# FFN phase: two more on-chip batch slots in place of the mean-add buffer, with the mean added in place

A Trainium2 kernel in raw Bass, reviewed for correctness before it was run.

## The reference

~~~python
import numpy as np
import jax
import jax.numpy as jnp
def _softmax(x, axis=-1):
    return jax.nn.softmax(x, axis=axis)
def _gelu(x):
    return jax.nn.gelu(x, approximate=True)
def _silu(x):
    return jax.nn.silu(x)
def _sigmoid(x):
    return jax.nn.sigmoid(x)
def _layernorm(x, axis=-1, eps=1e-05):
    m = jnp.mean(x, axis=axis, keepdims=True)
    v = jnp.var(x, axis=axis, keepdims=True)
    return (x - m) / jnp.sqrt(v + eps)
def _scatter_add(tgt, idx, src, axis=0):
    return tgt.at[idx].add(src)
def _segment_sum(src, seg, n):
    return jax.ops.segment_sum(src, seg, n)
kernel_name = 'mk_xattn_ffn_d1_seqx_r2_f5041a'
def setup_inputs(seed: int=0):
    np.random.seed(seed)
    _w = jnp.asarray
    def _rec_inputs():
        import jax
        import jax.numpy as jnp
        _rk = jax.random.key(seed)
        x = 7.22e-05 + 1 * jax.random.normal(jax.random.fold_in(_rk, 1), (64, 512, 512), jnp.float32)
        _lenS = 512 - jax.random.randint(jax.random.fold_in(_rk, 7), (64,), 0, max(1, 512 // 4) + 1, jnp.int32)
        _lenS2 = 77 - jax.random.randint(jax.random.fold_in(_rk, 8), (64,), 0, max(1, 77 // 4) + 1, jnp.int32)
        _ctx_1024P = jax.random.normal(jax.random.fold_in(_rk, 11), (64, 16, 512), jnp.float32)
        _ctx_1024c = jax.random.dirichlet(jax.random.fold_in(_rk, 511), 0.3 * jnp.ones((16,), jnp.float32), (64, 77))
        _ctx_1024t = jnp.einsum('bsk,bkd->bsd', _ctx_1024c, _ctx_1024P)
        _ctx_1024t = _ctx_1024t * jax.lax.rsqrt(jnp.mean(jnp.square(_ctx_1024t)) + 1e-12) * 0.953939
        ctx_1024 = 4.13588e-05 + 0.999923 * (_ctx_1024t + 0.3 * jax.random.normal(jax.random.fold_in(_rk, 611), (64, 77, 512), jnp.float32))
        return (x, ctx_1024)
    x, ctx_1024 = _rec_inputs()
    def _L0_xattn_setup():
        import jax, jax.numpy as jnp
        import numpy as np
        Q_HEADS, KV_HEADS, DIMS = (16, 4, 512)
        HEAD_DIM = DIMS // Q_HEADS
        GROUPS = Q_HEADS // KV_HEADS
        ROPE_BASE = 10000.0
        def rope(x):
            s, d = (x.shape[-2], x.shape[-1])
            inv_freq = 1.0 / ROPE_BASE ** (jnp.arange(0, d, 2, dtype=jnp.float32) / d)
            ang = jnp.arange(s, dtype=jnp.float32)[:, None] * inv_freq[None, :]
            cos, sin = (jnp.cos(ang), jnp.sin(ang))
            x1, x2 = (x[..., 0::2], x[..., 1::2])
            out = jnp.stack([x1 * cos - x2 * sin, x1 * sin + x2 * cos], axis=-1)
            return out.reshape(x.shape).astype(x.dtype)
        key = jax.random.key(seed)
        k1, k2, k3, k4, k5, k6 = jax.random.split(key, 6)
        B, S, E = (4, 1024, 512)
        q = jax.random.normal(k1, (B, S, E), dtype=jnp.float32)
        kv = jax.random.normal(k2, (B, S, E), dtype=jnp.float32)
        sc = 1.0 / np.sqrt(E)
        Wq = jax.random.normal(k3, (E, Q_HEADS, HEAD_DIM), dtype=jnp.float32) * sc
        Wk = jax.random.normal(k4, (E, KV_HEADS, HEAD_DIM), dtype=jnp.float32) * sc
        Wv = jax.random.normal(k5, (E, KV_HEADS, HEAD_DIM), dtype=jnp.float32) * sc
        Wo = jax.random.normal(k6, (HEAD_DIM, E), dtype=jnp.float32) / np.sqrt(HEAD_DIM)
        return {'q': q, 'kv': kv, 'Wq': Wq, 'Wk': Wk, 'Wv': Wv, 'Wo': Wo}
    _L0_xattn_all = _L0_xattn_setup()
    _L0_xattn_in = {k: v for k, v in _L0_xattn_all.items() if k in ('Wq', 'Wk', 'Wv', 'Wo')}
    del _L0_xattn_all
    def _L0_ffn_setup():
        import jax, jax.numpy as jnp
        import numpy as np
        IN_FEATURES = 512
        OUT_FEATURES = 512
        B, S = (8, 2048)
        key = jax.random.key(seed)
        kx, kw = jax.random.split(key)
        x = jax.random.normal(kx, (B, S, IN_FEATURES), dtype=jnp.float32)
        weight = jax.random.normal(kw, (OUT_FEATURES, IN_FEATURES), dtype=jnp.float32) * 0.1
        bias = jnp.zeros((OUT_FEATURES,), dtype=jnp.float32)
        return {'x': x, 'weight': weight, 'bias': bias}
    _L0_ffn_all = _L0_ffn_setup()
    _L0_ffn_in = {k: v for k, v in _L0_ffn_all.items() if k in ('weight', 'bias')}
    del _L0_ffn_all
    return {'x': x, 'ctx_1024': ctx_1024, 'L0_xattn_Wq': _L0_xattn_in['Wq'], 'L0_xattn_Wk': _L0_xattn_in['Wk'], 'L0_xattn_Wv': _L0_xattn_in['Wv'], 'L0_xattn_Wo': _L0_xattn_in['Wo'], 'L0_ffn_weight': _L0_ffn_in['weight'], 'L0_ffn_bias': _L0_ffn_in['bias']}
def reference(x, ctx_1024, L0_xattn_Wq, L0_xattn_Wk, L0_xattn_Wv, L0_xattn_Wo, L0_ffn_weight, L0_ffn_bias):
    import jax
    import jax.numpy as jnp
    def _L0_xattn_ref(q, kv, Wq, Wk, Wv, Wo):
        import jax, jax.numpy as jnp
        import numpy as np
        Q_HEADS, KV_HEADS, DIMS = (16, 4, 512)
        HEAD_DIM = DIMS // Q_HEADS
        GROUPS = Q_HEADS // KV_HEADS
        ROPE_BASE = 10000.0
        def rope(x):
            s, d = (x.shape[-2], x.shape[-1])
            inv_freq = 1.0 / ROPE_BASE ** (jnp.arange(0, d, 2, dtype=jnp.float32) / d)
            ang = jnp.arange(s, dtype=jnp.float32)[:, None] * inv_freq[None, :]
            cos, sin = (jnp.cos(ang), jnp.sin(ang))
            x1, x2 = (x[..., 0::2], x[..., 1::2])
            out = jnp.stack([x1 * cos - x2 * sin, x1 * sin + x2 * cos], axis=-1)
            return out.reshape(x.shape).astype(x.dtype)
        B, S, E = q.shape
        qh = jnp.einsum('bse,ehd->bshd', q, Wq)
        kh = jnp.einsum('bse,ehd->bshd', kv, Wk)
        vh = jnp.einsum('bse,ehd->bshd', kv, Wv)
        qh = qh.reshape(B, S, KV_HEADS, GROUPS, HEAD_DIM).transpose(0, 3, 2, 1, 4)
        kh = kh.transpose(0, 2, 1, 3)
        vh = vh.transpose(0, 2, 1, 3)
        qh = rope(qh)
        kh = rope(kh)
        scores = jnp.einsum('bghsd,bhad->bhsa', qh, kh)
        attn = jax.nn.softmax(scores / HEAD_DIM ** 0.5, axis=-1)
        out = jnp.einsum('bhsa,bhad->bhsd', attn, vh)
        out = out.mean(axis=1)
        return out @ Wo
    def _L0_ffn_ref(x, weight, bias):
        import jax, jax.numpy as jnp
        import numpy as np
        IN_FEATURES = 512
        OUT_FEATURES = 512
        B, S = (8, 2048)
        w_scale = jnp.mean(jnp.abs(weight))
        q_weight = jnp.sign(weight) * (jnp.abs(weight) > 0.5 * w_scale).astype(weight.dtype)
        i_scale = jnp.max(jnp.abs(x)) / 127.0
        q_input = jnp.clip(jnp.round(x / i_scale), -128.0, 127.0)
        out = jnp.einsum('bsk,ok->bso', q_input, q_weight) * w_scale * i_scale
        out = out + bias
        return out
    x = x + _L0_xattn_ref(_layernorm(x, axis=-1), ctx_1024, L0_xattn_Wq, L0_xattn_Wk, L0_xattn_Wv, L0_xattn_Wo)
    x = x + _L0_ffn_ref(_layernorm(x, axis=-1), L0_ffn_weight, L0_ffn_bias)
    return x
_drawn_inputs = setup_inputs
def setup_inputs(seed=0):
    import zlib
    import numpy as np
    out = dict(_drawn_inputs(seed))
    spreads = {'L0_ffn_bias': (0.0, 0.1)}
    factors = {}
    for name, (base, spread) in spreads.items():
        noise = np.random.default_rng([zlib.crc32(name.encode()), seed]).standard_normal(out[name].shape)
        drawn = base * np.exp(spread * noise) if base else spread * noise
        out[name] = jnp.asarray(drawn.astype(out[name].dtype))
    for name, factor in factors.items():
        out[name] = (out[name] * factor).astype(out[name].dtype)
    return out
~~~

## The kernel before

This version passed the check below.

Parts that the change does not touch are left out, as marked.

~~~python
from contextlib import ExitStack
import numpy as np
import concourse.bass as bass
from concourse import mybir
B, S, E = 64, 512, 512
CTX = 77
HEADS, GROUPS, D = 4, 4, 32
HD = HEADS * D
P = 128
EC = E // P
TPB = S // P
NP_ = B * TPB // 2
NT = B * TPB
SC = HEADS * CTX
VC = D + 2
HALF = P // 2
CHUNKS = 5
STARTS = [min(c * P, 2 * SC - P) for c in range(CHUNKS)]
FIRST_HEAD, HEADS_OF = (0, 1, 3, 4, 5), (3, 3, 2, 3, 3)
CROWS = B * CTX
CT = CROWS // P
CLAST = CROWS - CT * P
XS = 4
UN = 2 * XS
GRP = NP_ // UN
KEPT = 16
KEPT_TURNS = KEPT // XS
SLOTS = KEPT + XS
RING = SLOTS // XS
assert (B - KEPT) % KEPT == 0
ZEROED = 8
BR = 9
KFIRST = 8
CRING = 12
ORING = 8
WC = 2 * HD + HEADS
WQ_SUM, WQ_MEAN, WQ_CENTRE = 9, 14, 16
FW_SUM, FW_MEAN, FW_CUT, FW_TERN = 13, 19, 21, 22
BIAS_ROWS = 17
FW_T = FW_TERN + 4
KV_AHEAD = (14, 20)
X_AHEAD = (28, 32, 35, 38)
PROJ, ROPE, SCORE, VALUE, HEAD, RESID, STAT, RSTD = range(8)
BACK = RSTD - SCORE
EPS = 1e-5
MAGIC = float(12582912 + 0x6600)
HALF_OFFSET = 1536.0
ROPE_BASE = 10000.0
def segments():
    out = []
    for c, start in enumerate(STARTS):
        for n in range(2 * HEADS):
            lo, hi = max(c * P, CTX * n), min(c * P + P, CTX * (n + 1))
            if lo < hi:
                assert FIRST_HEAD[c] <= n < FIRST_HEAD[c] + HEADS_OF[c]
                out.append((c, lo - start, hi - lo, n - FIRST_HEAD[c], n % HEADS, lo - CTX * n))
    return out
def build(nc, x, ctx_in, wq, wk, wv, wo, fw, fb, ident_d, qcos_d, qsin_d, kcos_d, ksin_d, out):
    F32, F32R = mybir.dt.float32, mybir.dt.float32r
    F16, BF16 = mybir.dt.float16, mybir.dt.bfloat16
    ALU, ACT, AX = mybir.AluOpType, mybir.ActivationFunctionType, mybir.AxisListType
    SEGS = segments()
    K_DMAS, V_DMAS = HEADS, len(SEGS)
    xv = x.rearrange("b (p t) e -> b p t e", p=P)
    ov = out.rearrange("b (p t) e -> b p t e", p=P)
    ctx_rows = ctx_in.rearrange("b s e -> (b s) e")
    stack = ExitStack()
    with stack:
        def sb(name, shape, dt=F32):
            return stack.enter_context(nc.sbuf_tensor(name, shape, dt))
        def sem(name):
            return stack.enter_context(nc.semaphore(name))
        k_scr = nc.dram_tensor("k_scr", (P, CROWS), F32, kind="Internal").ap()
        v_scr = nc.dram_tensor("v_scr", (CROWS, HEADS, VC), F32, kind="Internal").ap()
        v_pairs = v_scr.rearrange("(c n a) h d -> c a n h d", n=2, a=CTX)
        with nc.sbuf_tensor("wkv_parts", [P, 2, EC, WC], F32R) as wkv_r, \
                nc.sbuf_tensor("cT_parts", [P, 2, 2, EC, P], F32R) as cT_parts:
            pass
        PARTS = 2 * EC * WC + 2 * 2 * EC * P
        x1_sb = sb("x1_sb", [P, SLOTS * TPB * E])
        x_sb = x1_sb[:, KEPT * TPB * E:].rearrange("p (k t e) -> p k t e", k=XS, t=TPB)
        with nc.sbuf_tensor("qm_sb", [P, 2, 2, E], F32) as qm_sb, \
                nc.sbuf_tensor("q16T_sb", [P, 2 * TPB, EC, P], F16) as q16T_sb, \
                nc.sbuf_tensor("u_sb", [P, 2, TPB, E], F32) as u_sb, \
                nc.sbuf_tensor("st_a", [P, NT], F32) as st_sb:
            pass
        st_a = st_sb[:, :]
        xT_sb = sb("xT_sb", [P, 2, EC, P])
        q_sb = sb("q_sb", [P, 2 * HD])
        qa_sb = sb("qa_sb", [P, 2 * HD])
        qb_sb = sb("qb_sb", [P, 2 * HD])
        qr_sb = sb("qr_sb", [P, 2 * HD])
        qT_sb = sb("qT_sb", [P, 2 * P])
        e_sb = sb("e_sb", [P, 2, SC])
        pT_sb = sb("pT_sb", [P, CHUNKS, P])
        pv_sb = sb("pv_sb", [P, 2, HEADS, VC])
        pw_sb = sb("pw_sb", [P, 2, HEADS, D + 1])
        pw2_sb = sb("pw2_sb", [P, 2, 2, D + 1])
        o_sb = sb("o_sb", [P, 2, D + 1])
        os_sb = sb("os_sb", [P, 2, 2, D], F32R)
        oT_sb = sb("oT_sb", [P, P], F32R)
        sq_sb = sb("sq_sb", [P, E], BF16)
        k_blk = sb("k_blk", [P, 2, 2, SC // 2])
        v_blk = sb("v_blk", [P, 2, CHUNKS, 2, max(HEADS_OF), VC])
        qcos = sb("qcos", [P, TPB, D])
        qsin = sb("qsin", [P, TPB, D])
        wqs = sb("wqs", [P, EC, HD])
        wst = sb("wst", [P, 2, E], F32R)
        bn_sb = sb("bn_sb", [P, 2, 2, 6])
        mv_sb = sb("mv_sb", [P, UN, 2, 3])
        ve_sb = sb("ve_sb", [P, 2, 2, 2])
        rs_flat = sb("rs_sb", [P, (NP_ + BACK) * 4])
        rs_sb = rs_flat[:, :].rearrange("p (j t n) -> p j t n", t=2, n=2)
        mx_sb = sb("mx_sb", [P, 2, 2, HEADS // 2])
        rinv_sb = sb("rinv_sb", [P, 2, HEADS])
        mhalf = sb("mhalf", [P, 2, 2])
        eps_sb = sb("eps_sb", [P, 2, 2])
        amax = sb("amax", [P, NT])
        mean1 = sb("mean1", [P, NT])
        cols = sb("cols", [P, 8])
        row_sb = sb("row_sb", [1, P + 2])
        ident = sb("ident", [P, P])
# ... lines 123 to 130 left out
        def early(*shape):
            n = int(np.prod(shape))
            v = x1_sb[:, at[0]:at[0] + n]
            at[0] += n
            names = "abcd"[:len(shape)]
# ... lines 136 to 164 left out
        w16 = early(EC, E // 2).bitcast(F16)
        assert at[0] <= KEPT * TPB * E
        xT_ps, y_ps, sc_ps, pT_ps = (
            stack.enter_context(nc.psum_tensor(n, [P, 2, 512], F32)) for n in ("xT_ps", "y_ps", "sc_ps", "pT_ps"))
        bank = [ps[:, n, :] for ps in (xT_ps, y_ps, sc_ps, pT_ps) for n in range(2)]
        def rows_of(ps, at0, n):
            return ps[:, :, at0:at0 + n * HALF].rearrange("p h (c r) -> p c h r", c=n)
        def scores():
            return sc_ps[:, :, 0:SC].rearrange("p n (h a) -> p n h a", a=CTX)
        ident_in, ktable_in, krest_in, qtable_in = (
            sem(n) for n in ("ident_in", "ktable_in", "krest_in", "qtable_in"))
        wq_in, wkv_in, wo_in, wo_rest_in, fw_in, fb_in = (
            sem(n) for n in ("wq_in", "wkv_in", "wo_in", "wo_rest_in", "fw_in", "fb_in"))
        c_in = [sem(f"c_in{n}") for n in range(CRING)]
        k_out = [sem(f"k_out{n}") for n in range(ORING)]
        v_out = [sem(f"v_out{n}") for n in range(ORING)]
        x_in = [sem(f"x_in{n}") for n in range(UN)]
        k_in = [sem(f"k_in{n}") for n in range(2)]
        v_in = [sem(f"v_in{n}") for n in range(2)]
        x1_out = [sem(f"x1_out{n}") for n in range(XS)]
        x1_in = [sem(f"x1_in{n}") for n in range(XS)]
        y_out = [sem(f"y_out{n}") for n in range(XS)]
        zeroed = sem("zeroed")
        prep = sem("prep")
        wo_ready, fsum_ready, fsum_done, f_tern = (
            sem(n) for n in ("wo_ready", "fsum_ready", "fsum_done", "f_tern"))
        fT_done, fT_copied = sem("fT_done"), sem("fT_copied")
        cT_done, cT_copied, kv_done, kr_ready, v_copied, kT_done, kT_copied = (
            sem(n) for n in ("cT_done", "cT_copied", "kv_done", "kr_ready", "v_copied",
                             "kT_done", "kT_copied"))
        k_copied, k_mul = sem("k_copied"), sem("k_mul")
        whi_ready, wlo_ready, wvb_ready, clo_ready = (
            sem(n) for n in ("whi_ready", "wlo_ready", "wvb_ready", "clo_ready"))
        rs_ready = sem("rs_ready")
        xT_done, xT_copied, q_done, q_copied = (
            sem(n) for n in ("xT_done", "xT_copied", "q_done", "q_copied"))
        rope_mul, qr_ready, qT_done, qT_copied = (
            sem(n) for n in ("rope_mul", "qr_ready", "qT_done", "qT_copied"))
        sc_done, mx_ready, sub_done, exp_done_t = (
            sem(n) for n in ("sc_done", "mx_ready", "sub_done", "exp_done_t"))
        pT_done, pT_copied, pv_done, pv_copied = (
            sem(n) for n in ("pT_done", "pT_copied", "pv_done", "pv_copied"))
        rinv_ready, o_part, o_ready, os_ready, wq_mean, wq_centred = (
            sem(n) for n in ("rinv_ready", "o_part", "o_ready", "os_ready", "wq_mean", "wq_centred"))
        wq_summed = sem("wq_summed")
        oT_done, oT_copied, y_done, added_t, sq_done, amax_done = (
            sem(n) for n in ("oT_done", "oT_copied", "y_done", "added_t", "sq_done", "amax_done"))
        bn_step, mv_ready, mean_ready = sem("bn_step"), sem("mv_ready"), sem("mean_ready")
        mid, var_ready, scale_T, scale_row, scale_B, scale_ready, bias_ready = (
            sem(n) for n in ("mid", "var_ready", "scale_T", "scale_row", "scale_B",
                             "scale_ready", "bias_ready"))
        quant_01, quant_23, qT2_done, qT2_copied, ffn_half, ffn_done, mean_added, sum_done_t = (
            sem(n) for n in ("quant_01", "quant_23", "qT2_done", "qT2_copied", "ffn_half", "ffn_done", "mean_added", "sum_done_t"))
        def at_least(eng, s, n):
            if isinstance(n, int) and n <= 0:
                return
            eng.wait_ge(s, n)
        def steps(eng, step):
            for k in range(UN):
                step(k, k, 0)
            with eng.Fori(1, GRP) as g:
                for k in range(UN):
                    step(g * UN + k, k, g)
            step(NP_, 0, GRP)
        def late(j):
            return j, j % UN, j // UN
        def stage(i, k, g, lag):
            if isinstance(i, int) and not 0 <= i - lag < NP_:
                return None
            return i - lag, (k - lag) % UN, g + (k - lag) // UN
        def x1_at(kj, gj, t=None):
            off = (gj % KEPT_TURNS) * (UN * 2 * E) + kj * 2 * E
            if t is None:
                return x1_sb[:, bass.ds(off, 2 * E)]
            return x1_sb[:, bass.ds(off + t * E, E)]
        def x1_turn(g, k):
            return (g % RING) * (XS * TPB * E) + k * TPB * E
        def stat_of(a, j, t, back):
            return a[:, bass.ds((j - KEPT if back else j + B - KEPT) * TPB + t, 1)]
        def rs2_of(j, t, back):
            return rs_flat[:, bass.ds(((j - KEPT if back else j + B - KEPT) * TPB + t) * 2 + 4 * BACK + 1, 1)]
        def wv_cols(part):
            return wkv_r[:, part, :, HD:WC].rearrange("p c (h d) -> p c h d", h=HEADS)
        def wv_part(part):
            return wv_cols(part)[:, :, :, 0:D]
        def wv_mean(part):
            return wv_cols(part)[:, :, :, D]
        block = stack.enter_context(nc.Block())
        @block.sync
        def _(sp):
            sp.dma_start(wkv[:, :, 0, :], wk.rearrange("(c p) n -> p c n", p=P)).then_inc(wkv_in, 16)
            for n in range(CRING):
# ... lines 257 to 282 left out
            def k_fetch(c, n, heads):
                sp.wait_ge(sc_done, 4 * c - 4)
                k_step(c, n, heads)
            def v_fetch(c, n, segs):
# ... lines 287 to 291 left out
            for j in range(CT + 3):
# ... lines 293 to 312 left out
                elif j == 11:
                    sp.dma_start(fbias, fb.unsqueeze(0).broadcast_to([BR, E])).then_inc(fb_in, 16)
                    sp.dma_start(qcos[:, :, :], qcos_d).then_inc(qtable_in, 16)
                    sp.dma_start(qsin[:, :, :], qsin_d).then_inc(qtable_in, 16)
                elif j in X_AHEAD:
                    x_load(X_AHEAD.index(j))
# ... lines 319 to 339 left out
            def store_x1(b, k, g):
                sp.dma_start(ov[bass.ds(b, 1)].rearrange("b p t e -> p (b t e)"),
                             x1_sb[:, bass.ds((g % KEPT_TURNS) * (XS * TPB * E) + k * TPB * E, TPB * E)])\
                  .then_inc(x1_out[k], 16)
            def kv_fetch(b, k, g):
                c, n = g * (XS // 2) + k // 2, k // 2
                if k % 2 == 0:
                    v_fetch(c, n, SEGS[:6])
                    k_fetch(c, n, (2, 3))
                else:
                    v_step(c, n, SEGS[6:])
                    if not isinstance(b, int) or b + 1 < B:
                        k_fetch(c + 1, 1 - n, (0, 1))
            k_fetch(2, 0, (0, 1))
            with sp.Fori(1, (B - KEPT) // XS + 1) as g:
                for k in range(XS):
                    batch_step(g * XS + k, k, g)
                    kv_fetch(g * XS + k, k, g)
            for b in range(B - KEPT + XS, B):
                batch_step(b, b % XS, b // XS, store=False)
                kv_fetch(b, b % XS, b // XS)
            def result_out(g, k, b):
                sp.wait_ge(sum_done_t, (g * XS + k) * TPB + TPB)
                sp.dma_start(ov[bass.ds(b, 1)].rearrange("b p t e -> p (b t e)"),
                             x1_sb[:, bass.ds(x1_turn(g, k), TPB * E)]).then_inc(y_out[k], 16)
            def x1_back(g, k):
                sp.wait_ge(y_out[k], (g - RING) * 16 + 16)
                sp.dma_start(x1_sb[:, bass.ds(x1_turn(g, k), TPB * E)],
                             ov[bass.ds(g * XS + k - KEPT, 1)].rearrange("b p t e -> p (b t e)"))\
                  .then_inc(x1_in[k], 16)
            for k in range(XS):
                sp.wait_ge(x1_out[k], 16 * KEPT_TURNS + 16 * ((B - KEPT) // XS))
            def two_out(g, k, first):
                for n in range(2):
                    result_out(g, k + n, (g * XS + k + n) - KEPT + (B if first else 0))
            def two_back(j, n):
                for m in range(2):
                    x1_back(j + (n + m) // XS, (n + m) % XS)
            for k in range(XS):
                sp.wait_ge(added_t, 4 * (B - XS + k) + 4)
                sp.dma_start(x1_sb[:, (KEPT + k) * TPB * E:(KEPT + k + 1) * TPB * E],
                             ov[k].rearrange("p t e -> p (t e)")).then_inc(x1_in[k], 16)
            for j in range(0, KEPT, 2):
                two_out(j // XS, j % XS, True)
                n = j - 2 + SLOTS
                if j >= 2:
                    two_back(n // XS, n % XS)
            FULL = (B - SLOTS + 2) // XS
            with sp.Fori(KEPT_TURNS, FULL) as g:
                for k in range(0, XS, 2):
                    two_out(g, k, False)
                    two_back(g + (k - 2) // XS + RING, (k - 2) % XS)
            for j in range(FULL * XS, B, 2):
                two_out(j // XS, j % XS, False)
                n = j - 2 + SLOTS
                if n < B:
                    two_back(n // XS, n % XS)
            for k in range(XS):
                sp.wait_ge(y_out[k], 16 * (B // XS))
        @block.gpsimd
        def _(pool):
            pool.memset(ones_sb[:, :], 1.0).then_inc(zeroed, 1)
            pool.memset(v_sb[:, :, :, D + 1:D + 2], 1.0).then_inc(zeroed, 1)
            pool.memset(k_blk[:, :, :, :], 0.0).then_inc(zeroed, 1)
            pool.memset(v_blk[:, :, :, :, :, :], 0.0).then_inc(zeroed, 1)
            pool.memset(mhalf[:, :, :], -0.5).then_inc(zeroed, 1)
            pool.memset(eps_sb[:, :, :], EPS).then_inc(zeroed, 1)
# ... lines 407 to 409 left out
            def swapped(ap):
                return ap.rearrange("p (a b) -> p a b", b=2)[:, :, ::-1]
            def ctx_step(j, n, rows=P):
                pool.wait_ge(k_copied, j + 1)
                at_least(pool, kr_ready, j - 1)
                for table, dst in ((kcos, ka_sb), (ksin, kb_sb)):
                    row = table[0:rows, bass.ds(j, 1), :]
                    pool.tensor_tensor(dst[0:rows, n, :].rearrange("p (h d) -> p h d", h=HEADS),
                                       ks_sb[0:rows, n, :].rearrange("p (h d) -> p h d", h=HEADS),
                                       row.broadcast_to([rows, HEADS, D]), ALU.mult).then_inc(k_mul, 1)
                at_least(pool, kT_done, j - 1)
                pool.wait_ge(k_mul, 2 * j + 2)
# ... lines 422 to 430 left out
            def turned(j, kj, table, dst):
                half = slice(2 * (kj % 2), 2 * (kj % 2) + 2)
                pool.tensor_tensor(dst[:, :].rearrange("p (t h d) -> p t h d", t=2, h=HEADS),
                                   q_sb[:, :].rearrange("p (t h d) -> p t h d", t=2, h=HEADS),
                                   table[:, half, :].unsqueeze(2).broadcast_to([P, 2, HEADS, D]),
                                   ALU.mult).then_inc(rope_mul, 1)
            def rope_first(j, kj, gj):
                at_least(pool, qr_ready, j)
                pool.wait_ge(q_copied, j + 1)
                turned(j, kj, qcos, qa_sb)
            def rope_sum(j, kj, gj):
                at_least(pool, qT_done, j)
                pool.wait_ge(rope_mul, 2 * j + 2)
                pool.tensor_tensor(qr_sb[:, :].rearrange("p (a b) -> p a b", b=2),
                                   qa_sb[:, :].rearrange("p (a b) -> p a b", b=2),
                                   swapped(qb_sb[:, :]), ALU.add).then_inc(qr_ready, 1)
            def var_eps(js, ks, at, score, rstd):
                if score:
# ... lines 449 to 457 left out
            def head_parts(j, kj, gj):
                pool.wait_ge(rinv_ready, j + 1)
                pool.tensor_tensor(pw_sb[:, :, :, :].rearrange("p t h d -> p (t h) d"),
                                   pv_sb[:, :, :, 0:D + 1].rearrange("p t h d -> p (t h) d"),
                                   rinv_sb[:, :, :].rearrange("p t h -> p (t h)").unsqueeze(2)
                                   .broadcast_to([P, 2 * HEADS, D + 1]), ALU.mult).then_inc(o_part, 1)
            def head_pairs(j, kj, gj):
                pool.wait_ge(o_part, 2 * j + 1)
# ... lines 466 to 520 left out
        def _(act):
            act.dma_start(wkv[:, :, 1, :], wv.rearrange("(c p) n -> p c n", p=P)).then_inc(wkv_in, 16)
            act.dma_start(wo4[0:D, :], wo).then_inc(wo_in, 16)
            act.wait_ge(wkv_in, 32)
            act.activation(wkv_r[:, 0, :, 0:HD], wkv[:, :, 0, :], ACT.Copy).then_inc(whi_ready, 1)
            act.activation(wv_part(0), wv_raw, ACT.Copy).then_inc(whi_ready, 1)
            def ctx_step(j, m, rows=P):
# ... lines 528 to 532 left out
            def ctx_late(j, rows=P):
                m, n = j % 2, j % ORING
                act.wait_ge(kv_done, j + 1)
                at_least(act, k_mul, 2 * (j - 1))
                act.activation(ks_sb[0:rows, m, :], bank[2 + m][0:rows, 0:HD], ACT.Copy).then_inc(k_copied, 1)
                at_least(act, v_out[n], 16 * (j // ORING))
                act.activation(v_sb[0:rows, n, :, 0:D + 1],
# ... lines 540 to 561 left out
            def values_copy(j, kj, gj):
                act.wait_ge(pv_done, j + 1)
                at_least(act, o_part, 2 * j)
                act.activation(pv_sb[:, :, :, :].rearrange("p t h d -> p (t h d)"),
                               bank[6][:, 0:2 * HEADS * VC], ACT.Copy).then_inc(pv_copied, 1)
            def queries_copy(j, kj, gj, resid):
                act.wait_ge(qT_done, j + 1)
# ... lines 569 to 583 left out
            def weights_copy(j, kj, gj):
                act.wait_ge(pT_done, j + 1)
                at_least(act, pv_done, j)
                act.activation(pT_sb[:, :, :].rearrange("p c (h r) -> p c h r", h=2),
                               rows_of(pT_ps, 0, CHUNKS), ACT.Copy).then_inc(pT_copied, 1)
            def exponential(j, kj, gj):
                act.wait_ge(rs_ready, j + 1)
                act.wait_ge(sub_done, j + 1)
                for t in range(2):
                    act.activation(e_sb[:, t, :], e_sb[:, t, :], ACT.Exp,
                                   scale=rs_sb[:, bass.ds(j, 1), t, 0]).then_inc(exp_done_t, 1)
            def step(i, k, g):
                proj, rope, score, value, head, resid, stat, rstd = (stage(i, k, g, lag) for lag in range(RSTD + 1))
# ... lines 597 to 619 left out
                if proj:
                    j, kj, gj = proj
                    act.wait_ge(q_done, j + 1)
                    at_least(act, rope_mul, 2 * j)
                    act.activation(q_sb[:, :], bank[0][:, 0:2 * HD], ACT.Copy).then_inc(q_copied, 1)
            steps(act, step)
            last = NP_ - 1
# ... lines 627 to 647 left out
            act.wait_ge(scale_ready, 1)
            act.wait_ge(mean_ready, NP_)
            def quantise(g, k, back, ts=(0, 1)):
                j = g * XS + k
                if back:
                    act.wait_ge(x1_in[k], (g - KEPT_TURNS) * 16 + 16)
                at_least(act, qT2_done, 2 * j - 1)
                for t in ts:
                    act.activation(qm_sb[:, 0, t, :], x1_sb[:, bass.ds(x1_turn(g, k) + t * E, E)], ACT.Copy,
                                   bias=MAGIC, scale=rs2_of(j, t, back)).then_inc(quant_01, 1)
            def quantise_2(g, k, back):
                j = g * XS + k
                at_least(act, qT2_done, 2 * j)
                act.activation(qm_sb[:, 1, 0, :], x1_sb[:, bass.ds(x1_turn(g, k) + 2 * E, E)], ACT.Copy,
                               bias=MAGIC, scale=rs2_of(j, 2, back)).then_inc(quant_23, 1)
            def add_mean(g, k, ts, back):
                j = g * XS + k
                for t in ts:
                    at_least(act, sum_done_t, 4 * (j - 2) + t + 1)
                    act.activation(u_sb[:, k % 2, t, :], x1_sb[:, bass.ds(x1_turn(g, k) + t * E, E)], ACT.Identity,
                                   bias=stat_of(mean1, j, t, back)).then_inc(mean_added, 1)
            def turn(g, k, back):
                j = g * XS + k
                left = B - j if isinstance(j, int) else B
                mean_back = not isinstance(j, int) or j + 1 >= KEPT
                if left > 2:
                    quantise(g + (k + 2) // XS, (k + 2) % XS, back)
                if left > 1:
                    add_mean(g + (k + 1) // XS, (k + 1) % XS, (0, 1), mean_back)
                if left > 2:
                    quantise_2(g + (k + 2) // XS, (k + 2) % XS, back)
                if left > 1:
                    add_mean(g + (k + 1) // XS, (k + 1) % XS, (2, 3), mean_back)
            quantise(0, 0, False, (0,))
            quantise_2(0, 0, False)
            quantise(0, 1, False)
            quantise_2(0, 1, False)
            add_mean(0, 0, range(TPB), False)
            for j in range(KEPT):
                turn(j // XS, j % XS, j + 2 >= KEPT)
            with act.Fori(KEPT_TURNS, B // XS - 1) as g:
                for k in range(XS):
                    turn(g, k, True)
# ... lines 691 to 693 left out
        def _(dve):
            done = [0]
            def then(ins):
                done[0] += 1
                ins.then_inc(prep, 1)
                dve.wait_ge(prep, done[0])
            def low_ctx(j, m, rows=P):
                dve.wait_ge(cT_copied, j + 1)
# ... lines 702 to 707 left out
            dve.wait_ge(ident_in, 16)
            dve.tensor_scalar(wo_t[0:D, 0:D], ident[0:D, 0:D], wo_m[0:D, 0:1], None, ALU.mult).then_inc(wo_ready, 1)
            dve.wait_ge(fsum_done, 1)
            then(dve.tensor_copy(wbar[:, :], bank[6][:, 0:D]))
# ... lines 712 to 731 left out
            for j in range(CT + 3):
# ... lines 733 to 741 left out
                if FW_SUM <= j < FW_SUM + EC:
# ... lines 743 to 746 left out
                    if c == EC - 1:
                        dve.tensor_reduce(cols[:, 0:1], fsum4, AX.X, ALU.add).then_inc(fsum_ready, 1)
                if j == WQ_CENTRE:
                    dve.wait_ge(wq_mean, 1)
# ... lines 751 to 772 left out
                if j == FW_CUT:
                    dve.wait_ge(fsum_done, 2)
                    then(dve.tensor_scalar(cols[:, 1:2], bank[6][:, HD:HD + 1], 1.0 / (E * E), None, ALU.mult))
                    dve.tensor_scalar(cols[:, 2:3], cols[:, 1:2], 0.5, None, ALU.mult).then_inc(prep, 1)
                    done[0] += 1
                    then(dve.tensor_scalar(cols[:, 3:4], cols[:, 1:2], -0.5, None, ALU.mult))
# ... lines 779 to 790 left out
            def largest_score(j, kj, gj):
                at_least(dve, pT_done, j)
                dve.wait_ge(sc_done, j + 1)
                dve.tensor_reduce(mx_sb[:, :, :, :].rearrange("p n t h -> p n (t h)"), scores(),
                                  AX.X, ALU.max).then_inc(mx_ready, 1)
# ... lines 796 to 814 left out
            def step(i, k, g):
# ... lines 816 to 818 left out
                if rope:
                    j, kj, gj = rope
                    dve.bn_stats(bn_sb[:, kj % 2, 1, :], x_sb[:, kj // 2, 2 * (kj % 2) + 1, :]).then_inc(bn_step, 1)
                    dve.wait_ge(bn_step, 2 * j + 2)
                if score:
# ... lines 824 to 830 left out
                if proj:
                    j, kj, gj = proj
                    dve.wait_ge(x_in[kj], gj * 16 + 16)
                    dve.bn_stats(bn_sb[:, kj % 2, 0, :], x_sb[:, kj // 2, 2 * (kj % 2), :]).then_inc(bn_step, 1)
                if resid:
                    add_rows(*resid)
# ... lines 837 to 855 left out
            def mids(ins):
                done[0] += 1
                ins.then_inc(mid, 1)
                dve.wait_ge(mid, done[0])
            dve.wait_ge(amax_done, NP_)
            dve.wait_ge(rs_ready, NP_ + BACK)
            rs2_all = rs_sb[:, BACK:NP_ + BACK, :, 1]
            mids(dve.tensor_tensor(st_a.rearrange("p (a t) -> p a t", t=2),
                                   amax[:, :].rearrange("p (a t) -> p a t", t=2), rs2_all, ALU.mult))
            dve.tensor_reduce(cols[:, 2:3], st_a, AX.X, ALU.max).then_inc(scale_T, 1)
            dve.wait_ge(scale_row, 1)
            dve.tensor_reduce(row_sb[0:1, 0:1], bank[0][0:1, 0:P], AX.X, ALU.max).then_inc(scale_B, 1)
            dve.wait_ge(scale_row, 2)
            mids(dve.tensor_scalar(cols[:, 4:5], bank[1][:, 0:1], 1.0 / 127.0, None, ALU.mult))
            dve.tensor_tensor(cols[:, 6:7], cols[:, 1:2], cols[:, 4:5], ALU.mult).then_inc(mid, 1)
            done[0] += 1
            mids(dve.reciprocal(cols[:, 5:6], cols[:, 4:5]))
            dve.tensor_scalar(cols[:, 6:7], cols[:, 6:7], 1e-30, None, ALU.max).then_inc(mid, 1)
            done[0] += 1
            dve.tensor_scalar(rs2_all, rs2_all, cols[:, 5:6], None, ALU.mult).then_inc(scale_ready, 1)
            dve.wait_ge(mid, done[0])
            def bias_rows():
                a, a1, a2, part, row = (cols[0:BR, 3:4], rcol[:, 6:7], rcol[:, 7:8], a16[:, :], rcol[:, 3:4])
                mids(dve.reciprocal(a, cols[0:BR, 6:7]))
                mids(dve.tensor_copy(part, a))
                mids(dve.tensor_tensor(a1, a, part, ALU.subtract))
                mids(dve.tensor_scalar(row, part, rcol[:, 0:1], None, ALU.mult))
                mids(dve.tensor_copy(part, a1))
                mids(dve.tensor_tensor(a2, a1, part, ALU.subtract))
                mids(dve.scalar_tensor_tensor(out=row, in0=part, scalar=rcol[:, 1:2], in1=row,
                                              op0=ALU.mult, op1=ALU.add))
                mids(dve.scalar_tensor_tensor(out=row, in0=a2, scalar=rcol[:, 2:3], in1=row,
                                              op0=ALU.mult, op1=ALU.add))
                mids(dve.tensor_scalar(bones[0:BR, :], ones_sb[0:BR, :], row, None, ALU.mult))
                dve.tensor_copy(brow[HALF:HALF + BR, :], brow[0:BR, :])
                dve.tensor_copy(bones[HALF:HALF + BR, :], bones[0:BR, :]).then_inc(bias_ready, 1)
            def unoffset(j, m, par):
                dve.wait_ge(qT2_done, 2 * j + m + 1)
                ps = (xT_ps, y_ps)[m]
                dve.tensor_scalar(q16T_sb[:, 4 * par + 2 * m:4 * par + 2 * m + 2, :, :].rearrange("p t c (n r) -> p (t c) n r", n=2),
                                  ps[:, :, 0:E // 2].bitcast(F16).rearrange("p n (b r) -> p b n r", r=HALF),
                                  -HALF_OFFSET, None, ALU.add).then_inc(qT2_copied, 1)
            def add(g, k, t):
                j = g * XS + k
                dve.wait_ge(mean_added, 4 * j + t + 1)
                if t % 2 == 0:
                    dve.wait_ge(ffn_done, 2 * j + t // 2 + 1)
                dve.scalar_tensor_tensor(out=x1_sb[:, bass.ds(x1_turn(g, k) + t * E, E)], in0=bank[4 + t][:, :],
                                         scalar=cols[:, 6:7], in1=u_sb[:, k % 2, t, :], op0=ALU.mult,
                                         op1=ALU.add).then_inc(sum_done_t, 1)
            def quantise(g, k, back, t=3):
                j = g * XS + k
                if back:
                    dve.wait_ge(x1_in[k], (g - KEPT_TURNS) * 16 + 16)
                at_least(dve, qT2_done, 2 * j)
                dve.tensor_scalar(qm_sb[:, t // 2, 1, :], x1_sb[:, bass.ds(x1_turn(g, k) + t * E, E)],
                                  rs2_of(j, t, back), MAGIC, ALU.mult, ALU.add)\
                   .then_inc(quant_23 if t == 3 else quant_01, 1)
            def turn(g, k, back):
                j = g * XS + k
                left = B - j if isinstance(j, int) else B
                for m in range(2):
                    if left > 1:
                        unoffset(j + 1, m, (k + 1) % 2)
                    if m == 1 and left > 2:
                        quantise(g + (k + 2) // XS, (k + 2) % XS, back)
                    for t in range(2):
                        add(g, k, 2 * m + t)
# ... lines 924 to 938 left out
        def _(pe):
# ... lines 940 to 965 left out
            pe.wait_ge(wo_ready, 1)
            pe.matmul(bank[6][:, 0:D], ones_sb[0:D, :], wo_t[0:D, 0:D], start=True, stop=True).then_inc(fsum_done, 1)
            ctx_T(1)
            pe.wait_ge(whi_ready, 2)
# ... lines 970 to 1023 left out
            def turn_weights(j, kj, gj):
# ... lines 1025 to 1027 left out
                for c, start in enumerate(STARTS):
                    last = halves(pT_ps, c * HALF, both[:, start:start + P])
                last.then_inc(pT_done, 1)
            def score_products(j, kj, gj, resid):
                slot, par = kj // 4, kj // 2 % 2
# ... lines 1033 to 1037 left out
                for t in range(2):
                    for n in range(2):
                        lo, hi, w = n * HALF, (n + 1) * HALF, SC // 2
                        last = pe.matmul(sc_ps[:, n, t * w:(t + 1) * w], qT_sb[lo:hi, t * P:(t + 1) * P],
                                         k_blk[lo:hi, slot, par, :], start=True, stop=True)
                last.then_inc(sc_done, 1)
            def output_products(j, kj, gj):
                at_least(pe, added_t, 2 * j)
# ... lines 1046 to 1062 left out
            def step(i, k, g):
# ... lines 1064 to 1090 left out
                if proj:
                    j, kj, gj = proj
                    pe.wait_ge(xT_copied, j + 1)
                    for t in range(2):
                        for c in range(EC):
                            last = pe.matmul(bank[0][:, t * HD:(t + 1) * HD], xT_sb[:, t, c, :], wqs[:, c, :],
                                             start=c == 0, stop=c == EC - 1)
                    last.then_inc(q_done, 1)
                if value:
                    value_products(*value)
# ... lines 1101 to 1105 left out
            score_products(*late(last), None)
            pe.wait_ge(q_copied, NP_)
            turn_heads(*late(last - 3), xT_ps, 0)
            value_products(*late(last - 1))
# ... lines 1110 to 1117 left out
            pe.wait_ge(scale_T, 1)
            pe.matmul(bank[0][0:1, 0:P], cols[:, 2:3], ident[:, :], start=True, stop=True).then_inc(scale_row, 1)
            pe.wait_ge(scale_B, 1)
            pe.matmul(bank[1][:, 0:1], ones_sb[0:1, :], row_sb[0:1, 0:1], start=True, stop=True)\
# ... lines 1122 to 1125 left out
            def q_T(j, m):
                at_least(pe, qT2_copied, 2 * j + m - 1)
                held(quant_23 if m else quant_01, 2 * j + 2, q23_count if m else q01_count, 2)
                for t in range(2):
                    for c in range(EC):
                        for n in range(2):
                            lo, hi, at0 = n * HALF, (n + 1) * HALF, (t * EC + c) * HALF // 2
                            q16 = qm_sb[lo:hi, m, t, c * P:(c + 1) * P].bitcast(F16)
                            last = pe.transpose(bank[2 * m + n][:, at0:at0 + HALF // 2].bitcast(F16), q16[:, ::2],
                                                ident16[lo:hi, lo:hi])
                last.then_inc(qT2_done, 1)
            def ffn(j, par, m, second):
                if second:
                    pe.wait_ge(ffn_half, 4 * j + 2 * m + 2)
                else:
                    at_least(pe, sum_done_t, 4 * j + 2 * m - 2)
                    pe.wait_ge(qT2_copied, 2 * j + m + 1)
                for c in range(EC):
                    for n in range(2):
# ... lines 1145 to 1147 left out
                        if c == EC - 1 and not second:
                            last.then_inc(ffn_half, 1)
                if second:
                    if isinstance(j, int) and j == 0:
                        pe.wait_ge(bias_ready, 1)
                    for n in range(2):
                        rows, t = slice(n * HALF, (n + 1) * HALF), 2 * m + (n ^ second)
                        last = pe.matmul(bank[4 + t][:, :], bones[rows, :], brow[rows, :], start=False, stop=True)
                    last.then_inc(ffn_done, 1)
            q_T(0, 0)
            q_T(0, 1)
# ... lines 1159 to 1169 left out
def kernel(**inputs):
# ... lines 1171 to 1197 left out
    aps = [nc.dram_tensor(n, a.shape, mybir.dt.from_np(a.dtype), kind="ExternalInput").ap()
           for n, a in arrays.items()]
    out = nc.dram_tensor("out_y", (B, S, E), mybir.dt.float32, kind="ExternalOutput").ap()
# ... lines 1201 to 1204 left out
~~~

## The change

The FFN phase keeps 22 batches of x1 on chip instead of 20. It frees the 16 KiB per partition of `u_sb` by adding the mean back in place in the x1 row. The two extra slots lie over attention buffers that go idle before the phase ends, so `first_back` can fetch batches 20 and 21 while the last residual adds still run. The ring index becomes `(g * XS + k) % SLOTS`, new waits on `quant_01` and `quant_23` order the in-place add against the quantise reads, and new semaphores order it against the final sum.

~~~diff
--- before.py
+++ after.py
@@ -24,10 +24,10 @@
 UN = 2 * XS
 GRP = NP_ // UN
 KEPT = 16
 KEPT_TURNS = KEPT // XS
-SLOTS = KEPT + XS
-RING = SLOTS // XS
+MORE = 2
+SLOTS = KEPT + XS + MORE
 assert (B - KEPT) % KEPT == 0
 ZEROED = 8
 BR = 9
 KFIRST = 8
@@ -76,22 +76,26 @@
         with nc.sbuf_tensor("wkv_parts", [P, 2, EC, WC], F32R) as wkv_r, \
                 nc.sbuf_tensor("cT_parts", [P, 2, 2, EC, P], F32R) as cT_parts:
             pass
         PARTS = 2 * EC * WC + 2 * 2 * EC * P
-        x1_sb = sb("x1_sb", [P, SLOTS * TPB * E])
-        x_sb = x1_sb[:, KEPT * TPB * E:].rearrange("p (k t e) -> p k t e", k=XS, t=TPB)
-        with nc.sbuf_tensor("qm_sb", [P, 2, 2, E], F32) as qm_sb, \
+        with nc.sbuf_tensor("x1_sb", [P, SLOTS * TPB * E], F32) as x1_sb, \
+                nc.sbuf_tensor("qm_sb", [P, 2, 2, E], F32) as qm_sb, \
                 nc.sbuf_tensor("q16T_sb", [P, 2 * TPB, EC, P], F16) as q16T_sb, \
-                nc.sbuf_tensor("u_sb", [P, 2, TPB, E], F32) as u_sb, \
                 nc.sbuf_tensor("st_a", [P, NT], F32) as st_sb:
             pass
+        sb("x1_both", [P, (KEPT + XS) * TPB * E])
+        x_sb = x1_sb[:, KEPT * TPB * E:(KEPT + XS) * TPB * E].rearrange("p (k t e) -> p k t e", k=XS, t=TPB)
         st_a = st_sb[:, :]
         xT_sb = sb("xT_sb", [P, 2, EC, P])
         q_sb = sb("q_sb", [P, 2 * HD])
         qa_sb = sb("qa_sb", [P, 2 * HD])
         qb_sb = sb("qb_sb", [P, 2 * HD])
         qr_sb = sb("qr_sb", [P, 2 * HD])
         qT_sb = sb("qT_sb", [P, 2 * P])
+        wqs = sb("wqs", [P, EC, HD])
+        qcos = sb("qcos", [P, TPB, D])
+        qsin = sb("qsin", [P, TPB, D])
+        k_blk = sb("k_blk", [P, 2, 2, SC // 2])
         e_sb = sb("e_sb", [P, 2, SC])
         pT_sb = sb("pT_sb", [P, CHUNKS, P])
         pv_sb = sb("pv_sb", [P, 2, HEADS, VC])
         pw_sb = sb("pw_sb", [P, 2, HEADS, D + 1])
@@ -99,13 +103,9 @@
         o_sb = sb("o_sb", [P, 2, D + 1])
         os_sb = sb("os_sb", [P, 2, 2, D], F32R)
         oT_sb = sb("oT_sb", [P, P], F32R)
         sq_sb = sb("sq_sb", [P, E], BF16)
-        k_blk = sb("k_blk", [P, 2, 2, SC // 2])
         v_blk = sb("v_blk", [P, 2, CHUNKS, 2, max(HEADS_OF), VC])
-        qcos = sb("qcos", [P, TPB, D])
-        qsin = sb("qsin", [P, TPB, D])
-        wqs = sb("wqs", [P, EC, HD])
         wst = sb("wst", [P, 2, E], F32R)
         bn_sb = sb("bn_sb", [P, 2, 2, 6])
         mv_sb = sb("mv_sb", [P, UN, 2, 3])
         ve_sb = sb("ve_sb", [P, 2, 2, 2])
@@ -182,8 +182,9 @@
         k_in = [sem(f"k_in{n}") for n in range(2)]
         v_in = [sem(f"v_in{n}") for n in range(2)]
         x1_out = [sem(f"x1_out{n}") for n in range(XS)]
         x1_in = [sem(f"x1_in{n}") for n in range(XS)]
+        x1_more = [sem(f"x1_more{n}") for n in range(MORE)]
         y_out = [sem(f"y_out{n}") for n in range(XS)]
         zeroed = sem("zeroed")
         prep = sem("prep")
         wo_ready, fsum_ready, fsum_done, f_tern = (
@@ -212,10 +213,11 @@
         bn_step, mv_ready, mean_ready = sem("bn_step"), sem("mv_ready"), sem("mean_ready")
         mid, var_ready, scale_T, scale_row, scale_B, scale_ready, bias_ready = (
             sem(n) for n in ("mid", "var_ready", "scale_T", "scale_row", "scale_B",
                              "scale_ready", "bias_ready"))
-        quant_01, quant_23, qT2_done, qT2_copied, ffn_half, ffn_done, mean_added, sum_done_t = (
-            sem(n) for n in ("quant_01", "quant_23", "qT2_done", "qT2_copied", "ffn_half", "ffn_done", "mean_added", "sum_done_t"))
+        quant_01, quant_23, qT2_done, qT2_copied, ffn_half, ffn_done, mean_01, mean_23, sum_done_t = (
+            sem(n) for n in ("quant_01", "quant_23", "qT2_done", "qT2_copied", "ffn_half", "ffn_done", "mean_01",
+                             "mean_23", "sum_done_t"))
         def at_least(eng, s, n):
             if isinstance(n, int) and n <= 0:
                 return
             eng.wait_ge(s, n)
@@ -237,9 +239,9 @@
             if t is None:
                 return x1_sb[:, bass.ds(off, 2 * E)]
             return x1_sb[:, bass.ds(off + t * E, E)]
         def x1_turn(g, k):
-            return (g % RING) * (XS * TPB * E) + k * TPB * E
+            return ((g * XS + k) % SLOTS) * (TPB * E)
         def stat_of(a, j, t, back):
             return a[:, bass.ds((j - KEPT if back else j + B - KEPT) * TPB + t, 1)]
         def rs2_of(j, t, back):
             return rs_flat[:, bass.ds(((j - KEPT if back else j + B - KEPT) * TPB + t) * 2 + 4 * BACK + 1, 1)]
@@ -362,9 +364,10 @@
                 sp.wait_ge(sum_done_t, (g * XS + k) * TPB + TPB)
                 sp.dma_start(ov[bass.ds(b, 1)].rearrange("b p t e -> p (b t e)"),
                              x1_sb[:, bass.ds(x1_turn(g, k), TPB * E)]).then_inc(y_out[k], 16)
             def x1_back(g, k):
-                sp.wait_ge(y_out[k], (g - RING) * 16 + 16)
+                ago, back = (SLOTS - k + XS - 1) // XS, (k - SLOTS) % XS
+                sp.wait_ge(y_out[back], (g - ago) * 16 + 16)
                 sp.dma_start(x1_sb[:, bass.ds(x1_turn(g, k), TPB * E)],
                              ov[bass.ds(g * XS + k - KEPT, 1)].rearrange("b p t e -> p (b t e)"))\
                   .then_inc(x1_in[k], 16)
             for k in range(XS):
@@ -374,22 +377,36 @@
                     result_out(g, k + n, (g * XS + k + n) - KEPT + (B if first else 0))
             def two_back(j, n):
                 for m in range(2):
                     x1_back(j + (n + m) // XS, (n + m) % XS)
+            def first_back(j, done):
+                sp.dma_start(x1_sb[:, j * TPB * E:(j + 1) * TPB * E],
+                             ov[j - KEPT].rearrange("p t e -> p (t e)")).then_inc(done, 16)
             for k in range(XS):
+                if k == XS - 1:
+                    sp.wait_ge(q_done, NP_)
+                    sp.wait_ge(qr_ready, NP_)
+                    sp.wait_ge(sc_done, NP_)
+                    sp.wait_ge(pT_done, NP_)
+                    for n in range(MORE):
+                        first_back(KEPT + XS + n, x1_more[n])
                 sp.wait_ge(added_t, 4 * (B - XS + k) + 4)
-                sp.dma_start(x1_sb[:, (KEPT + k) * TPB * E:(KEPT + k + 1) * TPB * E],
-                             ov[k].rearrange("p t e -> p (t e)")).then_inc(x1_in[k], 16)
+                first_back(KEPT + k, x1_in[k])
+            for n in range(MORE):
+                sp.wait_ge(x1_in[n], 16)
+                sp.wait_ge(x1_more[n], 16)
+                sp.sem_inc(x1_in[n], 16)
             for j in range(0, KEPT, 2):
                 two_out(j // XS, j % XS, True)
                 n = j - 2 + SLOTS
                 if j >= 2:
                     two_back(n // XS, n % XS)
             FULL = (B - SLOTS + 2) // XS
+            assert FULL * XS == B - SLOTS + 2
             with sp.Fori(KEPT_TURNS, FULL) as g:
                 for k in range(0, XS, 2):
                     two_out(g, k, False)
-                    two_back(g + (k - 2) // XS + RING, (k - 2) % XS)
+                    two_back(g + (k - 2 + SLOTS) // XS, (k - 2 + SLOTS) % XS)
             for j in range(FULL * XS, B, 2):
                 two_out(j // XS, j % XS, False)
                 n = j - 2 + SLOTS
                 if n < B:
@@ -662,11 +679,12 @@
                                bias=MAGIC, scale=rs2_of(j, 2, back)).then_inc(quant_23, 1)
             def add_mean(g, k, ts, back):
                 j = g * XS + k
                 for t in ts:
-                    at_least(act, sum_done_t, 4 * (j - 2) + t + 1)
-                    act.activation(u_sb[:, k % 2, t, :], x1_sb[:, bass.ds(x1_turn(g, k) + t * E, E)], ACT.Identity,
-                                   bias=stat_of(mean1, j, t, back)).then_inc(mean_added, 1)
+                    act.wait_ge(quant_23 if t >= 2 else quant_01, 2 * j + t % 2 + 1)
+                    row = x1_sb[:, bass.ds(x1_turn(g, k) + t * E, E)]
+                    act.activation(row, row, ACT.Identity, bias=stat_of(mean1, j, t, back))\
+                       .then_inc(mean_23 if t >= 2 else mean_01, 1)
             def turn(g, k, back):
                 j = g * XS + k
                 left = B - j if isinstance(j, int) else B
                 mean_back = not isinstance(j, int) or j + 1 >= KEPT
@@ -896,13 +914,13 @@
                                   ps[:, :, 0:E // 2].bitcast(F16).rearrange("p n (b r) -> p b n r", r=HALF),
                                   -HALF_OFFSET, None, ALU.add).then_inc(qT2_copied, 1)
             def add(g, k, t):
                 j = g * XS + k
-                dve.wait_ge(mean_added, 4 * j + t + 1)
+                dve.wait_ge(mean_23 if t >= 2 else mean_01, 2 * j + t % 2 + 1)
                 if t % 2 == 0:
                     dve.wait_ge(ffn_done, 2 * j + t // 2 + 1)
-                dve.scalar_tensor_tensor(out=x1_sb[:, bass.ds(x1_turn(g, k) + t * E, E)], in0=bank[4 + t][:, :],
-                                         scalar=cols[:, 6:7], in1=u_sb[:, k % 2, t, :], op0=ALU.mult,
+                row = x1_sb[:, bass.ds(x1_turn(g, k) + t * E, E)]
+                dve.scalar_tensor_tensor(out=row, in0=bank[4 + t][:, :], scalar=cols[:, 6:7], in1=row, op0=ALU.mult,
                                          op1=ALU.add).then_inc(sum_done_t, 1)
             def quantise(g, k, back, t=3):
                 j = g * XS + k
                 if back:
~~~

## The check

The check is the build for the chip, then a run in the instruction-level simulator with its race detector on. The run must end, and the outputs must be finite and agree with the reference within bounds. The ways it can end:

A. it passes
B. a data race: two accesses to the same memory (SBUF, PSUM or DRAM) that nothing orders, a PSUM bank conflict among them
C. a semaphore race: a wait that different increments can meet, or an increment or clear that is not ordered with a wait and can change what the wait sees
D. deadlock or hang: instructions wait on each other for ever, whether the build finds the cycle, the simulator stops, or the run times out
E. NaN or inf turns up in an output or on the way
F. wrong values: finite, but they differ from the reference by more than the check allows
G. a read of memory that was never written or still holds another tile's data, or an access out of bounds
H. the build refuses the kernel: no space, an operand or instruction that the hardware rules do not allow, or a check of the builder such as low-precision accumulation
I. the chip stops the program with an error

## The review, before the run

**Layout.** Offsets are bytes past the 20 slots of `x1_both`.
- The extra slots cover 0–16384. They lie over `xT_sb`, `q_sb`, `qa_sb`, `qb_sb`, `qr_sb`, `qT_sb`, `wqs`, `qcos`, `qsin`, `k_blk` (12288–14752) and the head of `e_sb` (14752–17216). `pT_sb` starts past the end.
- `qm_sb`, `q16T_sb` and `st_sb` follow and end at 33 KiB, as before. This overlay still ends 193 KiB past the start of `x1_both`.
- `qm_sb` and `q16T_sb` now cover `pT_sb` through `v_blk`, but they are first written after the scale chain (`amax_done`, `rs_ready`, `scale_ready`), when attention is over.
- `x_sb` is now bounded to slots 16–19.

**Early fetch into the extra slots.**
- `q_done` NP_ closes `xT_sb` and `wqs`.
- `qr_ready` NP_ follows `rope_mul`, so it closes `q_sb`, `qa_sb`, `qb_sb` and both tables.
- `sc_done` NP_ closes `qT_sb` and `k_blk`, and through the query copy also `qr_sb`.
- `pT_done` NP_ closes `e_sb`.
- The DRAM rows ov[4] and ov[5] are covered by the earlier `x1_out` waits.

**Ring arithmetic.**
- In `x1_back`, k=0..3 gives ago 6,6,5,5 and back 2,3,0,1. In each case 4(g−ago)+back = j−22.
- The prologue fetches 22–35. The loop runs g=4..10 and fetches 36–63. FULL is 11, and 44 = 64−22+2.
- Each `y_out` wait concerns the newest store on that semaphore.

**x1_in.** Batches 16–19 give 16 each. Batches 20 and 21 use `x1_more`, and `sp.sem_inc(x1_in[n], 16)` follows both waits. So `(g - KEPT_TURNS) * 16 + 16` stays exact and ends at 192.

**In-place rows.**
- Same-shape ACT and DVE updates are fine, and the numerics do not change.
- `mean_01` and `mean_23` each have one producer, ACT in order, so the waits in `add` are exact.
- For j<63, ACT has already passed a `qT2_done` wait that follows both quantise reads of that half of j. `quantise_2` for j+1 waits for 2(j+1), and PE reached that only after `quant_23` ≥ 2j+2. The data order therefore holds.

**Least trusted place: the new wait in `add_mean`**, `act.wait_ge(quant_23 if t >= 2 else quant_01, 2 * j + t % 2 + 1)`.
- `quant_23` has two producers. ACT increments it for t=2 in `quantise_2`, and DVE increments it for t=3 in `quantise`. Both wait for `qT2_done` ≥ 2j, and nothing orders one against the other.
- PE's old wait at 2j+2 needs both increments. The new wait for t=2 is at 2j+1, which either increment can meet.
- `quant_01` has the same shape at j=0: ACT does t=0, and DVE appears to do t=1, while ACT waits for 1.
- In most turns `qT2_done` already makes the wait redundant. The last batch has no such cover, because `turn` for j=62 skips `quantise` and `quantise_2`.
- ACT's last known point there is `qT2_done` ≥ 126, which is 126 counts of `quant_23`. It then waits for 127 before overwriting row 2 of batch 63.
- Both the 64th ACT increment and the 64th DVE increment are outstanding, and either makes 127. If DVE's arrives first, the wait does not show that ACT's own quantise has finished.
- ACT's queue is in order, so values should survive on silicon. A checker that asks which increments a wait stands for has two answers. The wait needed 2j+2.
- The kernel elsewhere waits on its own engine's semaphores (`mids`, and `qr_ready` on Pool), so program order alone does not seem to satisfy the checker.

**Other risks.** The modulus by 22 replaces a modulus by 5, which built, though there are more distinct index values per loop body. No wait exceeds its total count, and no cyclic wait was found. What remains uncertain is whether the detector credits the transitive and same-engine order.

Chances: A 37%, B 8%, C 45%, D 2%, E 1%, F 3%, G 1%, H 3%, I 0%.

Forecast: C

## The result

The version failed with a semaphore race.

~~~text
SemaphoreRace: Activation (I-3888) waits for semaphore $226 quant_23 >= 127, which can be met by Activation (I-3878) (incremented it to 127) and also by DVE (I-5268) (incremented it to 128): on hardware the wait may pass after either.
~~~

## The repair

A later version passed the same check. Against the failing version:

~~~diff
--- before.py
+++ after.py
@@ -208,20 +208,20 @@
         rinv_ready, o_part, o_ready, os_ready, wq_mean, wq_centred = (
             sem(n) for n in ("rinv_ready", "o_part", "o_ready", "os_ready", "wq_mean", "wq_centred"))
         wq_summed = sem("wq_summed")
         oT_done, oT_copied, y_done, added_t, sq_done, amax_done = (
             sem(n) for n in ("oT_done", "oT_copied", "y_done", "added_t", "sq_done", "amax_done"))
         bn_step, mv_ready, mean_ready = sem("bn_step"), sem("mv_ready"), sem("mean_ready")
         mid, var_ready, scale_T, scale_row, scale_B, scale_ready, bias_ready = (
             sem(n) for n in ("mid", "var_ready", "scale_T", "scale_row", "scale_B",
                              "scale_ready", "bias_ready"))
-        quant_01, quant_23, qT2_done, qT2_copied, ffn_half, ffn_done, mean_01, mean_23, sum_done_t = (
-            sem(n) for n in ("quant_01", "quant_23", "qT2_done", "qT2_copied", "ffn_half", "ffn_done", "mean_01",
+        quant_first, quant_01, quant_2, quant_3, qT2_done, qT2_copied, ffn_half, ffn_done, mean_01, mean_23, sum_done_t = (
+            sem(n) for n in ("quant_first", "quant_01", "quant_2", "quant_3", "qT2_done", "qT2_copied", "ffn_half", "ffn_done", "mean_01",
                              "mean_23", "sum_done_t"))
         def at_least(eng, s, n):
             if isinstance(n, int) and n <= 0:
                 return
             eng.wait_ge(s, n)
         def steps(eng, step):
             for k in range(UN):
                 step(k, k, 0)
             with eng.Fori(1, GRP) as g:
@@ -670,23 +670,26 @@
                     act.wait_ge(x1_in[k], (g - KEPT_TURNS) * 16 + 16)
                 at_least(act, qT2_done, 2 * j - 1)
                 for t in ts:
                     act.activation(qm_sb[:, 0, t, :], x1_sb[:, bass.ds(x1_turn(g, k) + t * E, E)], ACT.Copy,
                                    bias=MAGIC, scale=rs2_of(j, t, back)).then_inc(quant_01, 1)
             def quantise_2(g, k, back):
                 j = g * XS + k
                 at_least(act, qT2_done, 2 * j)
                 act.activation(qm_sb[:, 1, 0, :], x1_sb[:, bass.ds(x1_turn(g, k) + 2 * E, E)], ACT.Copy,
-                               bias=MAGIC, scale=rs2_of(j, 2, back)).then_inc(quant_23, 1)
+                               bias=MAGIC, scale=rs2_of(j, 2, back)).then_inc(quant_2, 1)
             def add_mean(g, k, ts, back):
                 j = g * XS + k
                 for t in ts:
-                    act.wait_ge(quant_23 if t >= 2 else quant_01, 2 * j + t % 2 + 1)
+                    if t == 3:
+                        act.wait_ge(quant_3, j + 1)
+                    elif t == 1 and isinstance(j, int) and j == 0:
+                        act.wait_ge(quant_first, 1)
                     row = x1_sb[:, bass.ds(x1_turn(g, k) + t * E, E)]
                     act.activation(row, row, ACT.Identity, bias=stat_of(mean1, j, t, back))\
                        .then_inc(mean_23 if t >= 2 else mean_01, 1)
             def turn(g, k, back):
                 j = g * XS + k
                 left = B - j if isinstance(j, int) else B
                 mean_back = not isinstance(j, int) or j + 1 >= KEPT
                 if left > 2:
                     quantise(g + (k + 2) // XS, (k + 2) % XS, back)
@@ -922,19 +925,19 @@
                 dve.scalar_tensor_tensor(out=row, in0=bank[4 + t][:, :], scalar=cols[:, 6:7], in1=row, op0=ALU.mult,
                                          op1=ALU.add).then_inc(sum_done_t, 1)
             def quantise(g, k, back, t=3):
                 j = g * XS + k
                 if back:
                     dve.wait_ge(x1_in[k], (g - KEPT_TURNS) * 16 + 16)
                 at_least(dve, qT2_done, 2 * j)
                 dve.tensor_scalar(qm_sb[:, t // 2, 1, :], x1_sb[:, bass.ds(x1_turn(g, k) + t * E, E)],
                                   rs2_of(j, t, back), MAGIC, ALU.mult, ALU.add)\
-                   .then_inc(quant_23 if t == 3 else quant_01, 1)
+                   .then_inc(quant_3 if t == 3 else quant_first, 1)
             def turn(g, k, back):
                 j = g * XS + k
                 left = B - j if isinstance(j, int) else B
                 for m in range(2):
                     if left > 1:
                         unoffset(j + 1, m, (k + 1) % 2)
                     if m == 1 and left > 2:
                         quantise(g + (k + 2) // XS, (k + 2) % XS, back)
                     for t in range(2):
@@ -1133,23 +1136,29 @@
             for j in (last - 1, last):
                 turn_heads(*late(j), xT_ps, 0)
                 output_products(*late(j))
             pe.wait_ge(scale_T, 1)
             pe.matmul(bank[0][0:1, 0:P], cols[:, 2:3], ident[:, :], start=True, stop=True).then_inc(scale_row, 1)
             pe.wait_ge(scale_B, 1)
             pe.matmul(bank[1][:, 0:1], ones_sb[0:1, :], row_sb[0:1, 0:1], start=True, stop=True)\
               .then_inc(scale_row, 1)
             q01_count, q23_count = pe.alloc_register("q01_count"), pe.alloc_register("q23_count")
-            pe.reg_mov(q01_count, 6)
-            pe.reg_mov(q23_count, 6)
+            pe.reg_mov(q01_count, 5)
+            pe.reg_mov(q23_count, 3)
             def q_T(j, m):
                 at_least(pe, qT2_copied, 2 * j + m - 1)
-                held(quant_23 if m else quant_01, 2 * j + 2, q23_count if m else q01_count, 2)
+                if isinstance(j, int) and j == 0 and m == 0:
+                    pe.wait_ge(quant_first, 1)
+                if m == 0:
+                    held(quant_01, 2 * j + 1, q01_count, 2)
+                else:
+                    held(quant_2, j + 1, q23_count, 0)
+                    held(quant_3, j + 1, q23_count, 1)
                 for t in range(2):
                     for c in range(EC):
                         for n in range(2):
                             lo, hi, at0 = n * HALF, (n + 1) * HALF, (t * EC + c) * HALF // 2
                             q16 = qm_sb[lo:hi, m, t, c * P:(c + 1) * P].bitcast(F16)
                             last = pe.transpose(bank[2 * m + n][:, at0:at0 + HALF // 2].bitcast(F16), q16[:, ::2],
                                                 ident16[lo:hi, lo:hi])
                 last.then_inc(qT2_done, 1)
             def ffn(j, par, m, second):
~~~

## Why

**The fault.** The change makes `add_mean` write its sum over the x1 row, so the row must not be overwritten before it has been quantised. For that the change adds `act.wait_ge(quant_23 if t >= 2 else quant_01, 2 * j + t % 2 + 1)`. For rows 2 and 3 the semaphore is `quant_23`, which two engines increment once per batch. ACT does so for t=2 in `quantise_2`, and DVE for t=3 in its `quantise`. The threshold treats the first count of a batch as ACT's and the second as DVE's, but no printed line fixes that order.

**The arithmetic.** For these rows, 2j + t % 2 + 1 = 127 holds only for t=2 and j=63, the last batch. Batches 0 to 62 give 63 × 2 = 126 counts. The two counts of batch 63 make 127 and 128. In the run, ACT (I-3878) made 127 and DVE (I-5268) made 128. Had DVE come first, the wait at 127 would have passed on DVE's increment, and that is the message.

**Why the last batch.** In every earlier turn `add_mean` of rows 2 and 3 for batch j+1 comes after `quantise_2` for batch j+2. That function waits for `qT2_done` at 2(j+2). PE reaches this count only after `q_T(j+1, 1)`, which itself needed `quant_23` at 2(j+1)+2. Both increments are therefore in before the new wait is reached.

Batch 0 is covered likewise. `quantise_2(0, 1)` waits for `qT2_done` at 2 before `add_mean(0, 0, range(TPB), False)`.

In the turn for j=62, `left` is 2, so both `left > 2` calls are skipped. ACT's last such wait is the one at 126, in `quantise_2` for batch 63. It says nothing of the two increments that follow. DVE's `quantise` for that batch waits for the same 126 (and for `x1_in`), so the two are unordered.

**The repair.** These lines remove the fault:
- `.then_inc(quant_2, 1)` in ACT and `.then_inc(quant_3 if t == 3 else quant_first, 1)` in DVE give each row's semaphore one producing engine.
- `if t == 3: act.wait_ge(quant_3, j + 1)` keeps DVE's quantise read of row 3 before ACT's in-place write of it.
- Row 2 has no wait left. Its quantise read and its overwrite are both ACT instructions in program order, and the check passes although, in batch 63, no semaphore orders the one after the other (in earlier batches `qT2_done` still does).

This is a cure. The ambiguous wait is gone, and the dependency between engines that remains has an exact count.

The PE lines follow from the split: the two `held` calls on `quant_2` and `quant_3`, and the start values 5 and 3. The old start value 6 is 2j+2 at j=2, and the new ones are 2j+1 and j+1 at j=2. The body of `held` is not printed.

The `quant_first` split is not tied to the message. It takes DVE's t=1 increment at batch 0 off `quant_01`. ACT had already passed `qT2_done` at 2 there, so on the printed lines this looks like tidying.

**Not settled.** Raising the t=2 threshold to 2j+2, or only dropping that wait, would also remove this ambiguity; neither was run. The evidence does not show whether the detector would have reported anything after this message.

## On a chip

No harm to the values is shown: of the engines' code printed, only ACT's own earlier `quantise_2` reads row 2 before the overwrite, and the Trainium skill's PSUM page describes ScalarE's queue as strict FIFO, while row 3's wait at 128 needs both increments. The tool says that on hardware the wait may pass after either increment; that this is harmless here rests on the code and that FIFO statement, and it was not run on a chip.

## The review in hindsight

The review named the fault and the letter. The deciding step was to list the producers of `quant_23` and to ask at which batch no other wait covers the new one: "The last batch has no such cover, because `turn` for j=62 skips `quantise` and `quantise_2`." Its 127 is the threshold in the tool's message.

Two side remarks need a limit. The remark that "program order alone does not seem to satisfy the checker" does not foretell a report for every pair: in batch 63 the repaired version has no semaphore that orders the overwrite of row 2 after its quantise read, and it passes; since the overwriting instruction itself reads that same row, this one pass does not refute the remark either. Of the waits cited as support, `mids` mostly guards reads of freshly written results, which is another kind of dependency, though in `bias_rows` one of them also stands between a read of `part` and its overwrite. The `qr_ready` wait on Pool does stand before an overwrite of `qa_sb`, but its presence does not show that the checker needs it.

"`quant_01` has the same shape at j=0" is right about the producers, but it does not say that `quantise_2(0, 1)` waits for `qT2_done` at 2 before `add_mean(0, ...)`. That place was covered, and the message did not name it.

## What to carry to other kernels

When a change adds a wait on an existing semaphore, list every engine that increments it. If two engines do and neither is ordered against the other, a count short of all the increments that can have arrived by then need not name its producer, so check whether the threshold needs all of them. Check the last trips of a software pipeline separately, because the look-ahead calls whose waits cover the earlier trips are skipped there. Where in-place reuse needs an order between engines, give each producer its own semaphore, as the repair that passed does.
